# A change to a kernel

A Trainium2 kernel in raw Bass. Each change is traced through the code before it is run; then its result is given, and at the end why.

## The kernel

This version passes the check below. Parts that the changes do not touch are left out, as marked.

~~~python
import concourse.bass as bass
from concourse import mybir
from contextlib import ExitStack
fp32 = mybir.dt.float32
bf16 = mybir.dt.bfloat16
i32 = mybir.dt.int32
ALU = mybir.AluOpType
ACT = mybir.ActivationFunctionType
AX = mybir.AxisListType
P = 128
D = 64
H = 4
C = H * D
K = 8
# ... lines 15 to 18 left out
GD = 8
GB = P // GD
GT = 3
REL = 12
# ... lines 23 to 28 stand in the diff
CODE = 1024
EXACT = 256
RANGE = 60.0
# ... lines 32 to 36 left out
class Sizes:
    def __init__(self, nodes, edges):
        self.N, self.E = nodes, edges
        self.NB = -(-nodes // (P * BC)) * BC
        self.HB = self.NB + 1
        self.NG = 2 * -(-edges // (2 * P * K))
# ... lines 43 to 48 left out
        first = self.NG // 2 // NR_BUF * NR_BUF
        self.groups = (first, self.NG - first)
# ... lines 51 to 56 left out
        self.GC = self.NB * GD
# ... lines 58 to 62 left out
    def up(self):
        self.n += 1
        return self.n
def span(a, w):
    return slice(a, a + w) if isinstance(a, int) else bass.ds(a, w)
def wait(eng, semaphore, value):
    if not isinstance(value, int) or value > 0:
        eng.wait_ge(semaphore, value)
def rounds(eng, n, emit, start=0):
    if n - start > 0:
        emit(start)
    if n - start > 2:
        with eng.Fori(start + 1, n - 1) as i:
            emit(i)
    if n - start > 1:
        emit(n - 1)
# ... lines 79 to 84 left out
def paired_parts(eng, counts, emit):
    first = 0
    for h, n in enumerate(counts):
        def two(i, first=first, h=h):
# ... lines 89 to 93 left out
def before(i, j, depth, width):
    return (j - depth, i + 1) if j >= depth else (j - depth + width, i)
# ... lines 96 to 99 left out
        ins = eng.activation(dist[:, k, :], iota, ACT.Abs, bias=minus(k))
# ... lines 101 to 103 left out
def gnn_kernel(nc, x, src, dst, ea, W, att, bias, gamma, beta, W1, b1, W2, b2, out):
    z = Sizes(x.shape[0], src.shape[0])
    NB, HB = z.NB, z.HB
# ... lines 107 to 112 left out
    def sb(ctx, name, shape, dt, side=None):
        return ctx.enter_context(nc.sbuf_tensor(own(name), shape, dt, side=side))
    def ps(ctx, name, shape, dt):
        return ctx.enter_context(nc.psum_tensor(own(name), shape, dt))
    def sem(ctx, name):
        if ctx not in stages:
            stages[ctx] = []
            ctx.callback(give_back, ctx)
        stages[ctx].append(nc.alloc_semaphore(own(name)))
        return stages[ctx][-1]
# ... lines 123 to 125 left out
    with top:
        m = {"x_in": x}
        m["rows"] = [nc.dram_tensor(f"rows{h}", (P * n, RW), fp32).ap() for h, n in enumerate(z.TTR)]
        m["rows_d"] = nc.dram_tensor("rows_d", (P * z.TTD, 2), fp32).ap()
# ... lines 130 to 136 stand in the diff
        m["io128"] = sb(top, "io128", [P, P], fp32)
        m["io128b"] = sb(top, "io128b", [P, P], bf16)
        m["pidx"] = sb(top, "pidx", [P, 1], fp32)
# ... lines 140 to 142 left out
        m["onesb"] = sb(top, "onesb", [P, P], bf16)
# ... lines 144 to 157 left out
            m["ioc"] = sb(lists, "ioc", [P, z.GC], fp16)
# ... lines 159 to 161 left out
            m["codes"] = sb(lists, "codes", [P, z.NR], fp32)
# ... lines 163 to 199 left out
def key_stage(nc, z, m, sb, ps, sem, x, src, dst):
    NB, HB, NG, T = z.NB, z.HB, z.NG, z.NG * K
    with ExitStack() as ctx:
        key = sb(ctx, "key", [P, 2, T], i32)
# ... lines 204 to 231 left out
        sided = sb(ctx, "sided", [P, T], bf16)
        cum = sb(ctx, "cum", [P, 2, HB], fp32)
        blank = sb(ctx, "blanktail", [P, 5 * UT, RW], fp32)
        flatb = sb(ctx, "flatb", [P, T], bf16)
# ... lines 236 to 239 left out
        third = sb(ctx, "third", [P, 1], i32)
        gone = sb(ctx, "gone", [1, 2, HB], fp32)
# ... lines 242 to 249 stand in the diff
        made = sem(ctx, "made")
        cleared = sem(ctx, "cleared")
# ... lines 252 to 272 left out
        body = (NG - 1) * P * K
        cut = z.groups[0] * K
        def load_keys(eng, to, a, base):
            full, tail = (z.rem - base) // K, (z.rem - base) % K
            eng.dma_start(to[:, 0:T - K].rearrange("p (g k) -> p g k", k=K),
                          a[base:base + body].rearrange("(g p k) -> p g k", p=P, k=K)).then_inc(loaded, 16)
# ... lines 279 to 282 left out
            if tail:
                eng.dma_start(to[full:full + 1, T - K:T - K + tail],
                              a[base + body + full * K:z.E].rearrange("(o k) -> o k", o=1)).then_inc(loaded, 16)
# ... lines 286 to 289 left out
        def _(eng):
# ... lines 291 to 293 left out
            eng.dma_start(flat[0:rows_flat, 0:T], rows).then_inc(flat_in, 16)
            eng.dma_start(flat[rows_flat:rows_flat + 1, 0:tail_flat], tail).then_inc(flat_in, 16)
            with nc.allow_non_contiguous_dma(reason="one number of each row"):
                eng.dma_start(flat[0:rows_flat - 1, T:T + 1], rows[1:rows_flat, 0:1]).then_inc(flat_in, 16)
                eng.dma_start(flat[rows_flat - 1:rows_flat, T:T + 1], tail[:, 0:1]).then_inc(flat_in, 16)
# ... lines 299 to 314 left out
        def _(eng):
# ... lines 316 to 326 left out
            eng.dma_start(m["pairs"][0:NG * P * K, :].rearrange("(g p k) c -> p g (k c)", p=P, k=K),
                          pair[:, :, :].rearrange("p (g k) c -> p g (k c)", k=K)).then_inc(pairs_out, 16)
# ... lines 329 to 331 left out
        def _(eng):
            eng.memset(key[:, :, :], NB * P).then_inc(cleared, 1)
            eng.memset(m["xn"][:, :, :], 0.0).then_inc(cleared, 1)
            eng.memset(none[:, :, :], -1.0).then_inc(cleared, 1)
# ... lines 336 to 350 left out
            eng.memset(m["onesb"][:, :], 1.0).then_inc(made, 1)
# ... lines 352 to 369 left out
        def _(eng):
            eng.wait_ge(made, 9)
            c = Count()
            eng.tensor_scalar(m["ident"][:, :], m["io128"][:, :], m["pidx"][:, 0:1], None,
                              ALU.is_equal).then_inc(v, c.up() and 1)
            eng.tensor_scalar(m["identb"][:, :], m["io128"][:, :], m["pidx"][:, 0:1], None,
                              ALU.is_equal).then_inc(v, c.up() and 1)
            eng.tensor_scalar(m["tri"][:, :], m["io128"][:, :], m["pidx"][:, 0:1], None,
                              ALU.is_gt).then_inc(v, c.up() and 1)
            for n, q in enumerate((0, P - 1)):
                eng.tensor_scalar(pick[:, n, :], m["onesf"][:, :], m["pidx"][:, 0:1], float(q), ALU.mult,
                                  ALU.is_equal).then_inc(v, c.up() and 1)
# ... lines 382 to 388 left out
            eng.tensor_scalar(lean[:, :], m["io128"][:, 0:HB], -1.0, 0.5, ALU.mult, ALU.add).then_inc(leaning, 1)
            eng.wait_ge(flat_in, 64)
            eng.tensor_scalar(flatl[:, :], flat[:, 0:T], EXACT - 1, None, ALU.bitwise_and).then_inc(v, c.up() and 1)
            eng.tensor_scalar(eighth[:, :], flat[:, 0:T], 3, None, ALU.arith_shift_right).then_inc(v, c.up() and 1)
# ... lines 393 to 395 left out
            eng.tensor_tensor(order[:, :], flat[:, 0:T], flat[:, 1:T + 1], ALU.is_gt).then_inc(v, c.up() and 1)
            eng.wait_ge(v, c.n)
            eng.tensor_reduce(disorder[:, :], order[:, :], AX.X, ALU.add).then_inc(v, c.up() and 1)
            eng.tensor_scalar(rel[:, :], eighth[:, :], base8[:, 0:1], None, ALU.subtract).then_inc(v, c.up() and 1)
            eng.tensor_scalar(from8[:, :], m["io128"][:, 0:REL], base8[:, 0:1], 1.0, ALU.add,
                              ALU.add).then_inc(v, c.up() and 1)
            eng.wait_ge(v, c.n)
            eng.tensor_scalar(from8[:, :], from8[:, :], float(CODE), None, ALU.mult).then_inc(v, c.up() and 1)
            eng.tensor_scalar(beyond[:, :], rel[:, T - 1:T], float(REL), None, ALU.is_ge).then_inc(v, c.up() and 1)
# ... lines 405 to 409 left out
            eng.tensor_tensor(each8[:, 1:REL], upto[:, 1:REL], upto[:, 0:REL - 1], ALU.subtract).then_inc(v, c.up() and 1)
# ... lines 411 to 415 left out
                eng.tensor_scalar(steps8[j % 2][:, :], m["codes"][:, :], from8[:, j:j + 1], each8[:, j:j + 1],
                                  ALU.is_ge, ALU.mult).then_inc(step_made[j % 2], 1)
            eng.wait_ge(loaded, 16 * loads)
            eng.tensor_scalar(tmp[:, :, :], key[:, :, :], 7, None, ALU.arith_shift_right).then_inc(v, c.up() and 1)
# ... lines 420 to 423 left out
            eng.tensor_scalar(tmp[:, :, :], key[:, :, :], P - 1, None, ALU.bitwise_and).then_inc(v, c.up() and 1)
            eng.tensor_scalar(neg[:, :, :], key[:, :, :], float(NB * P), float(-P), ALU.is_ge,
                              ALU.mult).then_inc(v, c.up() and 1)
            for n in range(2):
                eng.tensor_scalar(m[("src", "dst")[n]][:, :], key[:, n, :], float(z.N - 1), None,
# ... lines 429 to 433 left out
            eng.tensor_tensor(m["lo"][:, :], tmp[:, 1, :], neg[:, 1, :], ALU.add).then_inc(v, c.up() and 1)
            eng.scalar_tensor_tensor(m["ends"][:, :, 0], tmp[:, 0, :], -1.0, neg[:, 0, :], ALU.mult,
                                     ALU.subtract).then_inc(v, c.up() and 1)
# ... lines 437 to 442 stand in the diff
            eng.wait_ge(v, c.n)
            eng.scalar_tensor_tensor(neg[:, 1, :], tmp[:, 0, :], float(CODE), tmp[:, 1, :], ALU.mult,
                                     ALU.add).then_inc(v, c.up() and 1)
            eng.wait_ge(v, c.n)
            eng.tensor_tensor(pair[:, :, 1], neg[:, 0, :], neg[:, 1, :], ALU.add).then_inc(pairs_ready, 1)
# ... lines 448 to 451 left out
            eng.tensor_tensor(wide[:, :], pse[1][:, 0:NG], wide[:, :], ALU.subtract).then_inc(v, c.up() and 1)
# ... lines 453 to 457 left out
            eng.tensor_scalar(widest[:, :], widest[:, :], float(WIN), None, ALU.is_ge).then_inc(v, c.up() and 1)
# ... lines 459 to 467 left out
            eng.tensor_tensor(many8[:, 0:z.NR - 1], startf[:, 1:z.NR], startf[:, 0:z.NR - 1],
                              ALU.subtract).then_inc(v, c.up() and 1)
# ... lines 470 to 472 left out
            eng.tensor_scalar(full8[:, :], full8[:, :], float(GT * P), None, ALU.is_gt).then_inc(v, c.up() and 1)
# ... lines 474 to 485 left out
            eng.tensor_tensor(cnt[:, :, 0:HB - 1], cum[:, :, 0:HB - 1], cum[:, :, 1:HB],
                              ALU.subtract).then_inc(v, c.up() and 1)
            eng.tensor_copy(cnt[:, :, HB - 1:HB], cum[:, :, HB - 1:HB]).then_inc(v, c.up() and 1)
            eng.wait_ge(v, c.n)
            eng.tensor_scalar(cnti[:, :, :], cnt[:, :, :], float(P * UT - 1), None, ALU.add).then_inc(v, c.up() and 1)
# ... lines 491 to 499 left out
            for h in range(2):
                eng.tensor_scalar(gone[:, h, :], uni[0:1, h, :], 0.0, None, ALU.is_equal).then_inc(v, c.up() and 1)
                eng.tensor_scalar(spare[:, h, :], m["io128"][0:1, 0:HB], float(z.NUH[h] + 1), None,
                                  ALU.add).then_inc(v, c.up() and 1)
            eng.wait_ge(v, c.n)
            eng.tensor_tensor(spare[:, :, :], spare[:, :, :], incl[0:1, 0:2, :], ALU.subtract).then_inc(v, c.up() and 1)
# ... lines 506 to 510 left out
            eng.tensor_tensor(cnt[:, :, :], incl[:, :, :], uni[:, :, :], ALU.subtract).then_inc(v, c.up() and 1)
            eng.wait_ge(v, c.n)
            eng.tensor_scalar(m["base"][:, 0:2, :], cnt[:, :, :], float(P * UT), None, ALU.mult).then_inc(v, c.up() and 1)
            for n in range(2):
                eng.tensor_tensor(cmp[:, n, :, :], uidx[:, :, None].to_broadcast([P, z.UC, HB]),
                                  incl[:, n, None, :].to_broadcast([P, z.UC, HB]), ALU.is_ge).then_inc(v, c.up() and 1)
# ... lines 517 to 520 left out
            eng.tensor_scalar(blki[:, :, :], blkf[:, :, :], float(NB), None, ALU.min).then_inc(blk_ready, 1)
# ... lines 522 to 541 left out
def tally_stage(nc, z, m, sb, ps, sem):
    HB, NG = z.HB, z.NG
    with ExitStack() as ctx:
# ... lines 545 to 571 left out
        def _(eng):
# ... lines 573 to 576 left out
            def one_hots(i):
                for j in range(2):
                    wait(eng, oh_used[j], i)
                    eng.tensor_tensor(oh[j][:, :].rearrange("p (k h) -> p k h", h=HB),
                                      m["io50"][:, None, :].to_broadcast([P, K, HB]),
                                      m["hi_dst"][:, span((2 * i + j) * K, K)][:, :, None].to_broadcast([P, K, HB]),
                                      ALU.is_equal).then_inc(oh_ready[j], 1)
# ... lines 584 to 596 left out
            eng.tensor_scalar(blki[:, :], blkf[:, :], float(z.NB), None, ALU.min).then_inc(blk_ready, 1)
        @block.tensor
        def _(eng):
            def counts(i, first=False, last=False):
                for j in range(2):
                    eng.wait_ge(oh_ready[j], i + 1)
                    eng.matmul(psc[:, 0:K * HB], m["onesb"][:, :], oh[j][:, :], start=(first and j == 0),
                               stop=(last and j == 1), skip_group_check=True).then_inc(oh_used[j], 1)
# ... lines 605 to 610 left out
def spread_stage(nc, z, m, sb, ps, sem, ea):
    NB, HB, NG = z.NB, z.HB, z.NG
    PW = PARTS * WIN
    LO = C + D
    with ExitStack() as ctx:
        rows = [sb(ctx, f"rowS{s}", [P, K, RW], fp32) for s in range(NR_BUF)]
        idx = [sb(ctx, f"idx{s}", [P, K], i32) for s in range(NR_BUF)]
        oh = [sb(ctx, f"ohr{j}", [P, K + 1, HB], bf16) for j in range(2)]
        ranks = sb(ctx, "ranks", [P, K, HB], fp32)
        eaS = [sb(ctx, f"eaS{j}", [P, K, D], fp32) for j in range(2)]
        eaT = [sb(ctx, f"eaT{j}", [P, K // 2, P], fp32) for j in range(2)]
        low = [sb(ctx, f"low{j}", [P, K * P], bf16) for j in range(2)]
# ... lines 623 to 631 stand in the diff
        psr = ps(ctx, "psr", [P, 512], fp32)
        psa = [ps(ctx, f"psa{r}", [P, 512], fp32) for r in range(2)]
        cleared, v, begun = sem(ctx, "ohpad"), sem(ctx, "v_spread"), sem(ctx, "scatter_begun")
        ea_in = [sem(ctx, f"ea_in{j}") for j in range(2)]
        ea_kept = sem(ctx, "ea_kept")
        sent = [sem(ctx, f"sent{s}") for s in range(NR_BUF)]
        low_in = [sem(ctx, f"low_in{j}") for j in range(2)]
        win_in = [sem(ctx, f"win_in{j}") for j in range(2)]
        pair_in, cols_made, built, copied = ([sem(ctx, f"{n}{q}") for q in range(GQ)] for n in (
            "pair_in", "cols_made", "built", "copied"))
        oh_ready, ohT_made, ranked, summed, idx_ready, turned_ready, evacuated = (sem(ctx, n) for n in (
            "oh_ready", "ohT_made", "ranked", "summed", "idx_ready", "turned_ready", "evacuated"))
# ... lines 644 to 649 stand in the diff
        ea_g = ea[0:(NG - 1) * P * K, :].rearrange("(g p k) d -> g p k d", p=P, k=K)
        last = ea[(NG - 1) * P * K:z.E, :]
        low_g = m["dlow"].rearrange("p t -> (p t)").rearrange("(g o e) -> g o e", o=1, e=P * K)
        def step(b, s):
            return NR_BUF * b + s
        def later(b, s, d):
            return b + (s + d) // NR_BUF, (s + d) % NR_BUF
        def ea_landed(b, s):
            t = step(b, s)
            short = isinstance(t, int) and t == NG - 1 and full
            return (turns(b, s) + 1) * 16 + (16 if short else 0)
        def exists(b, s):
            return not isinstance(b, int) or step(b, s) < NG
        def dense(b):
            return not isinstance(b, int) or b < NB
        def turns(b, s):
            return NR_BUF // 2 * b + s // 2
        def closes(b, s):
            return s == 1 and (not isinstance(b, int) or 0 < b <= NB)
        def by_half(eng, emit):
# ... lines 670 to 675 stand in the diff
        @block.sync
        def _(eng):
            def load_ea(b, s):
                t = step(b, s)
# ... lines 680 to 692 left out
            def load_low(b, s):
                j = s % 2
                t = step(b, s)
                wait(eng, ohT_made, t - 1)
                a = low_g[t] if isinstance(t, int) else low_g[bass.ds(t, 1)].rearrange("a o e -> (a o) e")
                eng.dma_start(low[j][0:PW, :], a.to_broadcast([PW, P * K])).then_inc(low_in[j], 16)
            def load_window(b, s):
                j = s % 2
                t = step(b, s)
                d = eng.value_load(m["dst"][0:1, span(t * K, 1)], min_val=0, max_val=z.N - 1)
                wait(eng, pre_ready[1], t - 1)
                eng.dma_start(win[j][0:PW, :], m["ptab"][bass.ds(d * PARTS, PW), :]).then_inc(win_in[j], 16)
# ... lines 705 to 712 stand in the diff
                near, two = later(b, s, 1), later(b, s, 2)
                if exists(*two):
                    load_ea(*two)
                    load_low(*two)
                more = dense(near[0])
                if more:
                    load_pairs(*near, 0)
                    load_pairs(*near, 1)
                if exists(*two):
                    load_window(*two)
                if more:
                    load_pairs(*near, 2)
                    load_pairs(*near, 3)
            def blocks(b):
                for s in range(NR_BUF):
                    body(b, s)
# ... lines 729 to 737 left out
        def _(eng):
# ... lines 739 to 751 left out
            def blocks(b, h):
                for s in range(NR_BUF):
                    scatter(b, s, h)
            by_half(eng, blocks)
            after(eng, scatter)
            for s in range(NR_BUF):
                eng.wait_ge(sent[s], (NG + NR_BUF - 1 - s) // NR_BUF * 16 * K)
        @block.vector
        def _(eng):
            steps = 2
            def hots(b, s):
# ... lines 763 to 765 left out
                eng.tensor_tensor(
                    oh[j][:, 0:K, :], m["io50"][:, None, :].to_broadcast([P, K, HB]),
                    m["hi_src"][:, span(t * K, K)][:, :, None].to_broadcast([P, K, HB]),
                    ALU.is_equal).then_inc(oh_ready, 1)
            def windows(b, s):
                j = s % 2
                t = step(b, s)
                eng.wait_ge(low_in[j], (turns(b, s) + 1) * 16)
                wait(eng, pre_ready[1], t - 1)
                eng.tensor_scalar(ohT[j][0:PW, :, :].rearrange("p l k -> p (l k)"), low[j][0:PW, :],
                                  m["wsc"][0:PW, span(t, 1)], None, ALU.is_equal).then_inc(ohT_made, 1)
            def rank(b, s, h, between):
# ... lines 778 to 787 left out
                own(eng.tensor_tensor(
                    ranks[:, :, :], psr[:, 0:K * HB].rearrange("p (k h) -> p k h", h=HB),
                    m["base"][:, h, None, :].to_broadcast([P, K, HB]), ALU.add), 0)
                if closes(b, s):
                    eng.wait_ge(deg_ready, b)
# ... lines 793 to 795 left out
                own(eng.tensor_tensor(ranks[:, :, :], ranks[:, :, :], oh[j][:, 0:K, :], ALU.mult), 1)
                assert count.n == steps
                with nc.allow_low_precision(reason="one whole number under 2**24 in each sum"):
# ... lines 799 to 819 stand in the diff
                        column(b, s, 1, k)
                rank(b, s, h, between)
                if dense(b):
                    column(b, s, 1, 2)
                    adj(b, s, 2)
                if exists(*nxt):
                    hots(*nxt)
# ... lines 827 to 843 stand in the diff
            def keep(b, s, q, u):
                t = step(b, s)
                r = q % 2
                if s == 0 and q == 0:
                    if isinstance(b, int):
# ... lines 849 to 855 stand in the diff
            def softplus(b, s, h):
                t = step(b, s)
                eng.wait_ge(pre_ready[h], t + 1)
# ... lines 859 to 865 left out
            def evacuate(b, s):
                t = step(b, s)
# ... lines 868 to 873 left out
            def body(b, s, u=None):
                nxt = later(b, s, 1)
                if u is not None:
                    keep(b, s, 0, u)
                softplus(b, s, 0)
                if u is not None:
                    keep(b, s, 1, u)
                softplus(b, s, 1)
                if exists(*nxt):
                    evacuate(*nxt)
                if u is not None:
                    keep(b, s, 2, u)
                    keep(b, s, 3, u)
                    if s == NR_BUF - 1:
                        for q in range(GQ):
                            eng.wait_ge(copied[q], step(b, s) + 1)
                        to = m["adj"][b] if isinstance(b, int) else m["adj"][bass.ds(b, 1)].rearrange("o p c -> (o p) c")
                        eng.dma_start(to, cnts[u][:, :, :, :].rearrange("p s g d -> p (s g d)")).then_inc(stored[u], 16)
# ... lines 892 to 906 left out
        def _(eng):
            def turn(b, s):
                t = step(b, s)
# ... lines 910 to 914 left out
            def count(b, s, u):
                j = s % 2
                t = step(b, s)
# ... lines 918 to 929 stand in the diff
                for d in range(1, K + 1):
                    mm = eng.matmul(psr[:, d * HB:(K + 1) * HB], m["onesb"][:, :],
                                    oh[j][:, 0:K + 1 - d, :].rearrange("p k h -> p (k h)"),
                                    start=False, stop=(d == K), skip_group_check=True)
                mm.then_inc(ranked, 1)
            def product(b, s, h):
                j = s % 2
                t = step(b, s)
                eng.wait_ge(evacuated, t + 1)
                wait(eng, exp_done[h], t)
                for a in range(2):
                    for q in range(2):
                        eng.matmul(pre[h][:, q, a * C:(a + 1) * C], eaT[j][q * D:(q + 1) * D, 2 * h + a, :],
                                   m["W2d"][q * D:(q + 1) * D, :], start=(a == 0), stop=False, skip_group_check=True)
                eng.wait_ge(ohT_made, t + 1)
                eng.wait_ge(win_in[j], (turns(b, s) + 1) * 16)
                for a in range(2):
                    for q in range(2):
                        mm = eng.matmul(pre[h][:, q, a * C:(a + 1) * C], ohT[j][0:PW, :, 4 * h + 2 * a + q],
                                        win[j][0:PW, :], start=False, stop=True, skip_group_check=True)
                mm.then_inc(pre_ready[h], 1)
            def adj(b, s, q):
                t = step(b, s)
                r = q % 2
                o, c = before(t, q, 2, GQ)
# ... lines 955 to 961 stand in the diff
                nxt = later(b, s, 1)
                if u is not None:
                    adj(b, s, 0)
                product(b, s, 0)
                if u is not None:
                    adj(b, s, 1)
                product(b, s, 1)
                if exists(*nxt):
                    turn(*nxt)
                if u is not None:
                    adj(b, s, 2)
                if exists(*nxt):
                    count(*nxt, (after_u if u is None else u if s < NR_BUF - 1 else 1 - u))
                if u is not None:
                    adj(b, s, 3)
# ... lines 977 to 989 left out
def sort_stage(nc, z, m, sb, ps, sem):
    HB, NG, T = z.HB, z.NG, z.NG * K
    n_sort = NG // 2
    with ExitStack() as ctx:
# ... lines 994 to 1006 left out
        cleared, lob_ready, deg_ready = sem(ctx, "ohpadD"), sem(ctx, "lob_ready"), sem(ctx, "deg_readyD")
# ... lines 1008 to 1038 left out
        def _(eng):
            steps = 6
            def hots(i, j):
                g = (2 * i + j) * K
                wait(eng, oh_used[j], i)
                eng.tensor_tensor(
                    oh[j][:, 0:K, :], m["io50"][:, None, :].to_broadcast([P, K, HB]),
                    m["hi_dst"][:, span(g, K)][:, :, None].to_broadcast([P, K, HB]),
                    ALU.is_equal).then_inc(oh_ready[j], 1)
                eng.tensor_tensor(
                    ohlo[j][:, :, :], m["io128b"][:, None, :].to_broadcast([P, K, P]),
                    lob[:, span(g, K)][:, :, None].to_broadcast([P, K, P]),
                    ALU.is_equal).then_inc(oh_ready[j], 1)
            def rank(i, j):
                g = (2 * i + j) * K
                step = Count()
                def own(ins):
                    ins.then_inc(v, step.up() and 1)
                    eng.wait_ge(v, (i * 2 + j) * steps + step.n)
# ... lines 1058 to 1069 left out
                eng.tensor_scalar(lane[:, :], posi[:, :], P - 1, None, ALU.bitwise_and).then_inc(v, step.up() and 1)
# ... lines 1071 to 1083 left out
            eng.wait_ge(deg_ready, 1)
            eng.tensor_copy(m["deg"][:, :], psd[:, 0:z.NB])
        @block.tensor
        def _(eng):
            def products(i):
                for j in range(2):
                    eng.wait_ge(oh_ready[j], (i + 1) * 2)
                    wait(eng, summed[j], i)
                    eng.matmul(psr[j][:, 0:(K + 1) * HB], m["tri"][:, :],
                               oh[j][:, :, :].rearrange("p k h -> p (k h)"), start=True, stop=False,
                               skip_group_check=True)
# ... lines 1095 to 1106 left out
            eng.matmul(psd[:, 0:HB], m["onesb"][:, :], oh[0][:, K, :], start=False, stop=True,
                       skip_group_check=True).then_inc(deg_ready, 1)
def chunk_transform(nc, z, ctx, sb, ps, sem, m, name, source, w_sb, w_dma, cols, finish, each=None, set_up=None):
# ... lines 1110 to 1115 left out
    copied, turned, turned_sb, times, finished, w_in, begun = (
        sem(ctx, f"{name}_{s}") for s in ("copied", "turned", "evac", "times", "finished", "w_in", "begun"))
    block = ctx.enter_context(nc.Block())
    first = 4
# ... lines 1120 to 1141 left out
    def _(eng):
        def chunk(i):
            wait(eng, turned, i)
            eng.activation(xc[:, :, :].rearrange("p b d -> p (b d)"),
                           source[:, :, :].rearrange("p b d -> p (b d)")[:, span(i * BC * D, BC * D)],
                           ACT.Copy).then_inc(copied, 1)
# ... lines 1148 to 1150 left out
            eng.activation(xT[:, first * P:BC * P], psT[1][0:D, 0:(BC - first) * P], ACT.Copy).then_inc(turned_sb, 1)
        over(eng, chunk)
    @block.tensor
    def _(eng):
        def chunk(i):
            eng.wait_ge(copied, i + 1)
# ... lines 1157 to 1177 left out
def table_stage(nc, z, m, sb, ps, sem, W):
    HB = z.HB
    with ExitStack() as ctx:
# ... lines 1181 to 1192 left out
        def finish(eng, i, psW, finished):
# ... lines 1194 to 1205 left out
            for q, w in enumerate(widths):
                eng.tensor_tensor(flat(part[:, q * per:q * per + w], w), flat(psW[q][:, 0:w], w), cols(0, q, w),
                                  ALU.subtract).then_inc(v, 1)
# ... lines 1209 to 1212 left out
            for q, w in enumerate(widths):
                eng.tensor_tensor(flat(part[:, q * per:q * per + w], w), flat(part[:, q * per:q * per + w], w),
                                  cols(1, q, w), ALU.subtract).then_inc(v, 1)
# ... lines 1216 to 1246 left out
def half_stage(nc, z, m, sb, ps, sem, att):
    HB, NU = z.HB, z.NU
    n_it = NU // BU
    with ExitStack() as ctx:
# ... lines 1251 to 1282 left out
        def _(eng):
# ... lines 1284 to 1288 left out
            def body(i, h):
                for j in range(BU):
                    wait(eng, sp_read[j], i)
                    eng.dma_start(buf[j][:, :, 0, :], tiles(i, j, h)).then_inc(row_in[j], 16)
            paired_parts(eng, z.its, body)
        @block.gpsimd
        def _(eng):
            def body(i, h):
                for j in range(BU):
                    o, c = before(i, j, PRE, BU)
                    eng.wait_ge(row_in[j], (i + 1) * 16)
                    wait(eng, o_turned[o], c)
                    eng.sem_inc(keeping, 1)
                    eng.tensor_scalar(one[j % PRE][:, 1, :], m["io128b"][:, :], buf[j][:, 1, 0, C + D:C + D + 1], 0.0,
                                      ALU.add, ALU.is_equal).then_inc(second_ready[j], 1)
                    eng.tensor_copy(m["nloA"][:, span((i * BU + j) * UT, UT)], buf[j][:, :, 0, C + D])
                    o, c = before(i, j, 2, BU)
                    wait(eng, x_turned[o], c)
                    eng.sem_inc(keeping, 1)
                    eng.tensor_copy(eaC[j % 2][:, :, :], buf[j][:, :, 0, C:C + D]).then_inc(ea_kept[j], 1)
            paired_parts(eng, z.its, body)
        @block.vector
        def _(eng):
# ... lines 1312 to 1316 left out
                eng.tensor_scalar(one[q][:, 0, :], m["io128b"][:, :], buf[j][:, 0, 0, C + D:C + D + 1], 0.0,
                                  ALU.add, ALU.is_equal).then_inc(one_ready[j], 1)
# ... lines 1319 to 1333 left out
            def body(i, h):
                for j in range(BU):
                    if not (last(i) and j + PRE >= BU):
                        places(*seg(i, j + PRE, BU))
                    finish(i, j)
                eng.wait_ge(sp_read[BU - 1], i + 1)
                w = BU * UT
                eng.tensor_copy(m["alpha"][:, :, span(i * w, w)],
                                sums[:, :].rearrange("p (t h) -> p h t", h=H)).then_inc(kept, 1)
# ... lines 1343 to 1347 left out
        def _(eng):
# ... lines 1349 to 1365 left out
            def body(i, h):
                for j in range(BU):
                    if not (last(i) and j + 2 >= BU):
                        evacuate(*seg(i, j + 2, BU))
                    if not (last(i) and j + 1 >= BU):
                        softplus(*seg(i, j + 1, BU))
# ... lines 1372 to 1377 left out
        def _(eng):
# ... lines 1379 to 1404 left out
            def body(i, h):
                for j in range(BU):
                    b = eng.value_load(m["blkS"][0:1, 0, span(i * BU + j, 1)], min_val=0, max_val=HB - 1)
                    if not (last(i) and j + 1 >= BU):
                        turn(*seg(i, j + 1, BU))
                    product(i, j, b)
# ... lines 1411 to 1413 left out
def edge_stage(nc, z, m, sb, ps, sem, att, W):
    HB, NU = z.HB, z.NU
    n_it = NU // BU
    with ExitStack() as ctx:
# ... lines 1418 to 1453 left out
        def _(eng):
# ... lines 1455 to 1470 left out
            def body(i, h):
                for j in range(BU):
                    store(i, j, h)
                    if not last(i):
                        load(i + 1, j, h)
# ... lines 1476 to 1493 left out
        def _(eng):
# ... lines 1495 to 1499 left out
                eng.tensor_scalar(one[q][:, 0, :], m["io128b"][:, :], buf[j][:, 0, 2 * D:2 * D + 1], 0.0,
                                  ALU.add, ALU.is_equal).then_inc(one_ready[j], 1)
# ... lines 1502 to 1522 left out
            def body(i, h):
                for j in range(BU):
                    if not (last(i) and j + PRE >= BU):
                        places(*seg(i, j + PRE, BU))
                    finish(i, j)
                eng.wait_ge(sp_read[BU - 1], i + 1)
                w = BU * UT
                eng.tensor_copy(m["alpha"][:, :, span(i * w, w)],
                                sums[:, :].rearrange("p (t h) -> p h t", h=H)).then_inc(kept, 1)
# ... lines 1532 to 1536 left out
        def _(eng):
# ... lines 1538 to 1562 left out
            def body(i, h):
                for j in range(BU):
                    if not (last(i) and j + PRE >= BU):
                        places(*seg(i, j + PRE, BU))
                    if not (last(i) and j + 2 >= BU):
                        evacuate(*seg(i, j + 2, BU))
                    if not (last(i) and j + 1 >= BU):
                        softplus(*seg(i, j + 1, BU))
# ... lines 1571 to 1578 left out
        def _(eng):
# ... lines 1580 to 1591 left out
            def product(i, j, b):
# ... lines 1593 to 1596 left out
                for k in range(UT):
                    xt = xeT[q][:, k * P:(k + 1) * P]
                    eng.matmul(pre[j % PRE][:, k, 1, :], xt, Wsb[:, :], start=True, stop=True)
                    eng.matmul(pre[j % PRE][:, k, 0, :], xt[D:2 * D, :], Wsb[D:2 * D, :], start=True, stop=False,
                               skip_group_check=True)
# ... lines 1602 to 1606 left out
            def body(i, h):
                for j in range(BU):
                    b = eng.value_load(m["blkS"][0:1, 0, span(i * BU + j, 1)], min_val=0, max_val=HB - 1)
                    if not (last(i) and j + 1 >= BU):
                        turn(*seg(i, j + 1, BU))
                    product(i, j, b)
# ... lines 1613 to 1774 left out
                        ins = eng.tensor_scalar(pick[:, h, :], m["io128"][:, :], loA[:, span(t, 1)],
                                                A[:, h, span(t, 1)], ALU.is_equal, ALU.mult)
# ... lines 1777 to 1786 left out
                    eng.tensor_scalar(hot[:, :], m["io128"][:, :], loA[:, span(t, 1)], None,
                                      ALU.is_equal).then_inc(hot_ready, 1)
# ... lines 1789 to 1842 left out
def message_stage(nc, z, m, sb, ps, sem):
    n_it = z.NU // BU
    with ExitStack() as ctx:
# ... lines 1846 to 1851 left out
        lanes = sb(ctx, "lanes", [P, BU * UT], fp32)
# ... lines 1853 to 1878 left out
        def _(eng):
            def second(i, h):
                wait(eng, second_ready[BU - 1], i)
                eng.sem_inc(placing, 1)
                eng.tensor_copy(lanes[:, :], m["nloA"][:, span(i * BU * UT, BU * UT)]).then_inc(lanes_kept, 1)
                wait(eng, oj_used[WEIGHED[-1]], i)
                eng.sem_inc(placing, 1)
                eng.tensor_copy(heads[:, :, :], m["alpha"][:, :, span(i * BU * UT, BU * UT)]).then_inc(heads_kept, 1)
                eng.wait_ge(lanes_kept, i + 1)
                eng.wait_ge(heads_kept, i + 1)
                for j in range(BU):
                    if j in WEIGHED:
                        eng.wait_ge(oj_in[j], (i + 1) * 16)
                    wait(eng, summed[j], i)
                    eng.sem_inc(placing, 1)
                    if j in WEIGHED:
                        eng.tensor_tensor(msg[j][:, :, 0:C].rearrange("p k (h d) -> p k h d", h=H), oj[j][:, :, :, :],
                                          heads[:, :, j * UT:(j + 1) * UT].rearrange("p h t -> p t h")[:, :, :, None]
                                          .to_broadcast([P, UT, H, D]), ALU.mult).then_inc(oj_used[j], 1)
                    else:
                        eng.tensor_scalar(one[j][:, 1, :], m["io128"][:, :], lanes[:, j * UT + 1:j * UT + 2], 0.0,
                                          ALU.add, ALU.is_equal).then_inc(second_ready[j], 1)
            paired_parts(eng, z.its, second)
        @block.scalar
        def _(eng):
# ... lines 1904 to 1910 left out
            def body(i, h):
                for j in range(BU):
                    if not (last(i) and j + 1 >= BU):
                        away(*seg(i, j + 1, BU))
                    eng.wait_ge(dist_ready, i * BU + j + 1)
                    n = UT if j in WEIGHED else 1
                    eng.activation(one[j % ND][:, 0:n, :], dist[j % ND][:, 0:n, :], ACT.Relu, bias=1.0,
                                   scale=-1.0).then_inc(one_ready[j], 1)
                    eng.copy(msg[j % ND][:, :, C:C + H],
                             m["alpha"][:, :, span((i * BU + j) * UT, UT)].rearrange("p h t -> p t h"))\
                       .then_inc(weights_ready[j], 1)
# ... lines 1922 to 1924 left out
        def _(eng):
# ... lines 1926 to 1942 left out
            def body(i, h):
                for j in range(BU):
                    b = eng.value_load(m["blkS"][0:1, 0, span(i * BU + j, 1)], min_val=0, max_val=z.HB - 1)
                    if not (last(i) and j + 2 >= BU):
                        product(*seg(i, j + 2, BU))
                    add(i, j, b)
# ... lines 1949 to 1995 left out
    NB, n_it = z.NB, z.NB // BC
# ... lines 1997 to 2161 left out
def conv_stage(nc, z, m, sb, ps, sem, b1, w, b2, out):
    NB, n_it = z.NB, z.NB // BC
    PW = (BC // 2) * P
    OPEN = 4
    with ExitStack() as ctx:
# ... lines 2167 to 2240 left out
        def _(eng):
# ... lines 2242 to 2270 left out
            def first(i):
                for j in range(BC):
                    block_sum(0, i, j)
                    if not isinstance(i, int) or i > 0:
                        if j == 1:
                            turn(i - 1)
                        if j == 3:
                            transform(i - 1)
            def second(i):
                for j in range(BC):
                    block_sum(1, i, j)
# ... lines 2282 to 2413 left out
def gather_stage(nc, z, m, sb, ps, sem, n):
    n_it = z.NUD // BU
    with ExitStack() as ctx:
# ... lines 2417 to 2429 left out
        def bodies(eng, emit):
            def pair(i):
# ... lines 2432 to 2441 left out
        def _(eng):
            eng.wait_ge(rd_in, 16)
            def emit(i, a):
                for j in range(BU):
                    wait(eng, got[a * BU + j], i * 16 * UT)
                t = (2 * i + a) * BU * UT
                eng.copy(idx[a][:, :], rd[:, span(t, BU * UT), 0].bitcast(i32)).then_inc(idx_ready[a], 1)
            bodies(eng, emit)
        @block.gpsimd
        def _(eng):
            eng.memset(m["agg"][:, :, :], 0.0).then_inc(cleared, 1)
            eng.wait_ge(wrote, 16)
            def emit(i, a):
                eng.wait_ge(idx_ready[a], i + 1)
                for j in range(BU):
                    s = a * BU + j
                    wait(eng, summed[s], i)
                    eng.sem_inc(begun, 1)
                    for k in range(UT):
                        eng.indirect_dma_start(
                            out=g[s][:, k, :], out_offset=None, in_=m["gtab"][n],
                            in_offset=bass.IndirectOffsetOnAxis(ap=idx[a][:, j * UT + k:j * UT + k + 1], axis=0))\
                           .then_inc(got[s], 16)
            bodies(eng, emit)
        @block.vector
        def _(eng):
# ... lines 2468 to 2475 left out
                    eng.tensor_scalar(one[q][:, k, :], m["io128"][:, :],
                                      rd[:, span(t, 1), 1],
                                      None, ALU.is_equal).then_inc(one_ready[s], 1)
# ... lines 2479 to 2487 left out
            def emit(i, a):
                for j in range(BU):
                    places(i, a, j)
                    add(i, a, j)
            bodies(eng, emit)
        @block.tensor
        def _(eng):
            def emit(i, a):
                for j in range(BU):
                    s, q = a * BU + j, j % 2
                    o, c = before(i, s, BU, NS)
                    eng.wait_ge(one_ready[s], (i + 1) * UT)
                    eng.wait_ge(got[s], (i + 1) * 16 * UT)
                    wait(eng, added[o], c)
                    for k in range(UT):
                        mm = eng.matmul(psg[j][:, 0:D], one[q][:, k, :], g[s][:, k, :], start=(k == 0),
                                        stop=(k == UT - 1))
                    mm.then_inc(summed[s], 1)
            bodies(eng, emit)
def close_stage(nc, z, m, sb, ps, sem, n, b, out):
    NB = z.NB
# ... lines 2509 to 2563 left out
~~~

## The check

Each version is built for the chip and then run in the instruction-level simulator with its race detector on. The run must end, and the outputs must be finite and agree with the reference within bounds. A version can fail by a data race, a semaphore race, a deadlock, NaN or inf, wrong values, a read of memory that it has not written, or a refusal by the build. The simulator fills memory that was never written with NaN and refuses most reads of bytes that still belong to an earlier tile. The race detector takes semaphore waits and drains, with what follows from them, as order. Queue order serves between TensorE's matmuls and transposes, except in the row-tile case below; on another engine it does not order a compute instruction's write after an earlier compute instruction's read, whatever the distance. It also counts as data races, when nothing orders them, two engines on one PSUM bank and 32-partition quadrant, reads included; two matmuls from different row tiles of one tiling mode into one bank and quadrant; and two Pool instructions in which different Q7 cores both read or both write the same 16 partitions, the cores being counted from each operand's start partition. A wait on an engine's compute instruction covers its earlier compute instructions. Most reads of SBUF or PSUM bytes last written under another tensor's name are refused, padding included.

## Change 1, to the kernel above

~~~diff
--- before.py
+++ after.py
@@ -23,6 +23,7 @@
 WIN = 42
 PARTS = 3
 EARLY = 2
+FIELDS = 3
 RW = C + D + 2
 NR_BUF = 4
 GQ = GB // NR_BUF
@@ -130,7 +131,7 @@
         m["ptab"] = nc.dram_tensor("ptab", (HB * P * PARTS, C), bf16).ap()
         m["dlow"] = nc.dram_tensor("dlow", (P, z.NG * K), bf16).ap()
         m["blk"] = nc.dram_tensor("blk", (3, P * z.UC), i32).ap()
-        m["pairs"] = nc.dram_tensor("pairs", (z.NG * P * K + GT * P, 2), fp32).ap()
+        m["pairs"] = nc.dram_tensor("pairs", (z.NG * P * K + GT * P, FIELDS), fp32).ap()
         m["adj"] = nc.dram_tensor("adj", (NB, P, NB * P), bf16).ap()
         m["gtab"] = [nc.dram_tensor(f"gtab{n}", (NB * P, D), fp32).ap() for n in range(2)]
         m["io50"] = sb(top, "io50", [P, HB], bf16)
@@ -242,8 +243,8 @@
         spare = sb(ctx, "spare", [1, 2, HB], fp32)
         thirdf = sb(ctx, "thirdf", [P, 1], fp32)
         widest = sb(ctx, "widest", [P, 1], fp32)
-        pair = sb(ctx, "pair", [P, T, 2], fp32)
-        none = sb(ctx, "none", [P, GT, 2], fp32)
+        pair = sb(ctx, "pair", [P, T, FIELDS], fp32)
+        none = sb(ctx, "none", [P, GT, FIELDS], fp32)
         psq = [ps(ctx, f"psq{n}", [P, 512], fp32) for n in range(2)]
         psc = ps(ctx, "psc", [P, 512], fp32)
         pse = [ps(ctx, f"pse{n}", [P, 512], fp32) for n in range(2)]
@@ -437,6 +438,7 @@
             eng.tensor_copy(m["ends"][:, :, 1].bitcast(i32), m["dst"][:, :]).then_inc(v, c.up() and 1)
             eng.wait_ge(v, c.n)
             eng.tensor_copy(pair[:, :, 0], m["ends"][:, :, 0]).then_inc(v, c.up() and 1)
+            eng.tensor_scalar(pair[:, :, 2], key[:, 1, :], float(CODE // GD), None, ALU.mult).then_inc(v, c.up() and 1)
             eng.tensor_scalar(tmp[:, 0, :], key[:, 1, :], 3, None, ALU.arith_shift_right).then_inc(v, c.up() and 1)
             eng.tensor_scalar(tmp[:, 1, :], key[:, 1, :], GD - 1, None, ALU.bitwise_and).then_inc(v, c.up() and 1)
             eng.tensor_scalar(neg[:, 0, :], m["hi_src"][:, :], float(GD), None, ALU.mult).then_inc(v, c.up() and 1)
@@ -623,9 +625,11 @@
         ohT = [sb(ctx, f"ohT{j}", [P, P, K], bf16) for j in range(2)]
         win = [sb(ctx, f"win{j}", [P, C], bf16) for j in range(2)]
         lg = [sb(ctx, f"lgS{h}", [P, 2, 2 * C], fp32) for h in range(2)]
-        pair = [sb(ctx, f"pairS{q}", [P, GT, 2], fp32) for q in range(GQ)]
-        one_s = [sb(ctx, f"one_s{r}", [P, GT, P], bf16) for r in range(2)]
-        one_c = [sb(ctx, f"one_c{r}", [P, GT, z.GC], bf16) for r in range(2)]
+        pair = [sb(ctx, f"pairS{j}", [P, GQ, GT, FIELDS], fp32) for j in range(2)]
+        lanes = sb(ctx, "lanesS", [P, GQ, GD], fp32)
+        hotd = [sb(ctx, f"hotd{u}", [P, GT, NR_BUF, GQ, GD], bf16) for u in range(2)]
+        one_s = [sb(ctx, f"one_s{q}", [P, GT, P], bf16) for q in range(GQ)]
+        one_c = [sb(ctx, f"one_c{q}", [P, GT, z.GC], bf16) for q in range(GQ)]
         cnts = [sb(ctx, f"cnts{u}", [P, NB, GB, GD], bf16) for u in range(2)]
         turned = ps(ctx, "turnedS", [P, K // 2, P], fp32)
         pre = [ps(ctx, f"preS{h}", [P, 2, 2 * C], fp32) for h in range(2)]
@@ -644,6 +648,7 @@
         pre_ready, exp_done, out_ready = ([sem(ctx, f"{n}S{h}") for h in range(2)] for n in (
             "pre_ready", "exp_done", "out_ready"))
         deg_ready = sem(ctx, "deg_ready")
+        lanes_made, hotd_made = sem(ctx, "lanes_made"), sem(ctx, "hotd_made")
         stored = [sem(ctx, f"adj_stored{u}") for u in range(2)]
         block = ctx.enter_context(nc.Block())
         full, tail = z.rem // K, z.rem % K
@@ -670,6 +675,18 @@
             cut = z.groups[0] // NR_BUF
             rounds(eng, cut, lambda b: emit(b, 0))
             rounds(eng, NB, lambda b: emit(b, 1), cut)
+        def by_half_in_twos(eng, emit):
+            cut = z.groups[0] // NR_BUF
+            assert cut % 2 == 1 and NB % 2 == 1
+            def first(i):
+                emit(2 * i, 0, 0)
+                emit(2 * i + 1, 0, 1)
+            def second(i):
+                emit(cut + 2 * i, 1, 1)
+                emit(cut + 2 * i + 1, 1, 0)
+            rounds(eng, cut // 2, first)
+            emit(cut - 1, 0, 0)
+            rounds(eng, (NB - cut) // 2, second)
         def after(eng, emit):
             for t in range(NR_BUF * NB, NG):
                 emit(t // NR_BUF, t % NR_BUF)
@@ -705,8 +722,9 @@
             def load_pairs(b, s, q):
                 t = step(b, s)
                 e = eng.value_load(m["startS"][0:1, span(t * GQ + q, 1)], min_val=0, max_val=NG * P * K)
-                wait(eng, cols_made[q], t)
-                eng.dma_start(pair[q][:, :, :].rearrange("p k c -> p (k c)"),
+                wait(eng, cols_made[q], t - 1)
+                wait(eng, hotd_made, t - 1)
+                eng.dma_start(pair[s % 2][:, q, :, :].rearrange("p k c -> p (k c)"),
                               m["pairs"][bass.ds(e, GT * P), :].rearrange("(p k) c -> p (k c)", k=GT))\
                    .then_inc(pair_in[q], 16)
             def body(b, s):
@@ -799,21 +817,31 @@
                     eng.tensor_reduce(idx[s][:, :], ranks[:, :, :], AX.X, ALU.add).then_inc(idx_ready, 1)
             def column(b, s, q, k):
                 t = step(b, s)
-                r = q % 2
                 if k == 0:
                     eng.wait_ge(pair_in[q], (t + 1) * 16)
-                    o, c = before(t, q, 2, GQ)
-                    wait(eng, built[o], c)
-                eng.tensor_scalar(one_c[r][:, k, :], m["ioc"][:, :], m["codes"][:, span(t * GQ + q, 1)],
-                                  pair[q][:, k, 1:2], ALU.add, ALU.is_equal)
-                ins = eng.tensor_scalar(one_s[r][:, k, :], m["io128b"][:, :], pair[q][:, k, 0:1], 0.0, ALU.add,
+                    wait(eng, built[q], t)
+                eng.tensor_scalar(one_c[q][:, k, :], m["ioc"][:, :], m["codes"][:, span(t * GQ + q, 1)],
+                                  pair[s % 2][:, q, k, 1:2], ALU.add, ALU.is_equal)
+                ins = eng.tensor_scalar(one_s[q][:, k, :], m["io128b"][:, :], pair[s % 2][:, q, k, 0:1], 0.0, ALU.add,
                                         ALU.is_equal)
                 if k == GT - 1:
                     ins.then_inc(cols_made[q], 1)
             def adj(b, s, q):
                 for k in range(GT):
                     column(b, s, q, k)
-            def body(b, s, h=1):
+            def lane_hots(b, s, u):
+                t = step(b, s)
+                if s == 0:
+                    wait(eng, deg_ready, b - 1)
+                for q in range(GQ):
+                    eng.wait_ge(cols_made[q], t + 1)
+                for k in range(GT):
+                    ins = eng.scalar_tensor_tensor(hotd[u][:, k, s, :, :],
+                                                   pair[s % 2][:, :, k, 2:3].to_broadcast([P, GQ, GD]),
+                                                   m["codes"][:, span(t * GQ, 1)], lanes[:, :, :], ALU.subtract,
+                                                   ALU.is_equal)
+                ins.then_inc(hotd_made, 1)
+            def body(b, s, h=1, u=0):
                 nxt = later(b, s, 1)
                 def between(k):
                     if dense(b):
@@ -827,17 +855,22 @@
                     windows(*nxt)
                 if dense(b):
                     adj(b, s, 3)
+                    lane_hots(b, s, u)
                 if dense(nxt[0]):
                     adj(*nxt, 0)
-            def blocks(b, h):
+            def blocks(b, h, u):
                 for s in range(NR_BUF):
-                    body(b, s, h)
+                    body(b, s, h, u)
+            for q in range(GQ):
+                eng.tensor_scalar(lanes[:, q, :], m["io128"][:, 0:GD], float(CODE // GD), float(q * CODE),
+                                  ALU.mult, ALU.add).then_inc(lanes_made, 1)
+            eng.wait_ge(lanes_made, GQ)
             for j in range(2):
                 eng.memset(oh[j][:, K, :], 0.0).then_inc(cleared, 1)
             hots(0, 0)
             windows(0, 0)
             adj(0, 0, 0)
-            by_half(eng, blocks)
+            by_half_in_twos(eng, blocks)
             after(eng, body)
         @block.scalar
         def _(eng):
@@ -849,7 +882,6 @@
                         wait(eng, stored[u], b // 2 * 16)
                     else:
                         eng.wait_ge(stored[u], (b - u) * 8)
-                    wait(eng, deg_ready, b - 1)
                 eng.wait_ge(built[q], t + 1)
                 eng.activation(cnts[u][:, :, GQ * s + q, :], psa[r][:, 0:z.GC].rearrange("p (t d) -> p t d", d=GD),
                                ACT.Copy).then_inc(copied[q], 1)
@@ -918,12 +950,11 @@
                 eng.wait_ge(oh_ready, t + 1)
                 wait(eng, summed, t)
                 if closes(b, s):
-                    for q in range(GQ):
-                        eng.wait_ge(copied[q], t - 1)
-                    for c in range(NB):
+                    eng.wait_ge(hotd_made, t - 1)
+                    for k in range(GT):
                         mm = eng.matmul(psr[:, (K + 1) * HB:(K + 1) * HB + 1],
-                                        cnts[1 - u][:, c, :, :].rearrange("p g d -> p (g d)"), m["onesb"][:, 0:1],
-                                        start=(c == 0), stop=(c == NB - 1), skip_group_check=True)
+                                        hotd[1 - u][:, k, :, :, :].rearrange("p s q d -> p (s q d)"),
+                                        m["onesb"][:, 0:1], start=(k == 0), stop=(k == GT - 1), skip_group_check=True)
                     mm.then_inc(deg_ready, 1)
                 eng.matmul(psr[:, 0:(K + 1) * HB], m["tri"][:, :], oh[j][:, :, :].rearrange("p k h -> p (k h)"),
                            start=True, stop=False, skip_group_check=True)
@@ -955,7 +986,7 @@
                 eng.wait_ge(cols_made[q], t + 1)
                 wait(eng, copied[o], c)
                 for k in range(GT):
-                    mm = eng.matmul(psa[r][:, 0:z.GC], one_s[r][:, k, :], one_c[r][:, k, :], start=(k == 0),
+                    mm = eng.matmul(psa[r][:, 0:z.GC], one_s[q][:, k, :], one_c[q][:, k, :], start=(k == 0),
                                     stop=(k == GT - 1))
                 mm.then_inc(built[q], 1)
             def body(b, s, u=None, after_u=1):
~~~

### Trace

1. The diff, hunk by hunk.
 - `FIELDS = 3`: DRAM `pairs`, key-stage `pair` and `none` widen from 2 to 3 columns.
 - Key stage: a new write of `pair[:, :, 2]`, equal to dst * 128.
 - Spread buffers: `pair` goes from four `[P, GT, 2]` (by q) to two `[P, GQ, GT, FIELDS]` (by step parity). `lanes` and `hotd[2]` are new. `one_s` and `one_c` go from two to four.
 - Semaphores `lanes_made` and `hotd_made` are new. `pair_in` stays one per q.
 - `by_half_in_twos` is new and replaces `by_half` on VectorE.
 - `load_pairs`: the wait `cols_made[q] >= t` becomes `>= t - 1`, with `hotd_made >= t - 1` added.
 - `column` waits on `built[q] >= t`; `lane_hots` is new.
 - ScalarE drops its `deg_ready` wait.
 - TensorE `count` multiplies `hotd[1 - u]` (GT matmuls) instead of `cnts[1 - u]` (NB matmuls).
 - TensorE `adj` indexes by q.

2. Key stage. `pair[:, :, 2]` is written on VectorE before a later `wait_ge(v, c.n)` and before the `pairs_ready` increment, so the store is ordered behind it. The memset of `none` takes the whole tile, and the source AP `pair[:, :, :]` carries three columns. Since `c` is a running count, the new increment shifts this engine's own waits with it. The values stay exact in fp32: a dst near 6272 gives about 803,000, below 2^24.

3. Are the lane codes right? `lanes[q, d] = 128*d + 1024*q`. Field 2 is `128*dst = 1024*(dst >> 3) + 128*(dst & 7)`. Subtracting `codes[t*GQ]`, which by its use in `one_c` is the group base 1024*4t, leaves `1024*q + 128*d` exactly for group 4t+q. At t=1, dst=45 gives 5760 - 4096 = 1664 = 1*1024 + 5*128, so q=1, d=5. Flattening `hotd` over (s q d) gives 4*4*8 = 128 columns in dst order, and 45 = 1*32 + 1*8 + 5. Rows beyond the group in a 384-row load belong to another q and do not match. The values hold.

4. Operands. `scalar_tensor_tensor` takes SBUF inputs starting at partition 0, a `[P,1]` fp32 scalar, and broadcasts a size-1 dim to `[P, GQ, GD]`. The output is bf16 0/1. `lanes` is written by four instructions and covered by `wait_ge(lanes_made, GQ)`. Each `hotd[u]` gets all k and all four s before it is read. Nothing is read unwritten here.

5. Loop parity. With an illustrative cut of 25 and NB of 49, `first` emits blocks 0..23 with u = 0,1 alternating, then block 24 has u=0. `second` emits 25 with u=1, 26 with u=0, up to 48 with u=0. TensorE closes block 49 with `after_u=1` and reads `hotd[0]`, which matches block 48. The exact sizes behind the asserts are not printed, so no build failure follows from them.

6. `hotd` reuse. Closing at t = 4b+1 waits for `hotd_made >= 4b`, which is all of block b-1. Overwriting at block b, s=0 waits for `deg_ready >= b-1`, which is the close that read block b-2. For b=2 it is value 1, the read of block 0. No cycle arises: `lane_hots(b-1, 3)` is issued before `rank(b, 1)` waits for `deg_ready`. The removed ScalarE wait guarded `cnts` against the old matmuls, which are gone.

7. `one_s[q]` and `one_c[q]`: `wait(eng, built[q], t)` means the matmuls of step t-1 on that buffer are complete. PSUM banks `psa[r]` keep their `copied` wait. This closes.

8. `pair[s % 2]` bytes. Load t overwrites the slot of step t-2. `cols_made[q] >= t-1` covers columns 0..t-2, and `hotd_made >= t-1` covers `lane_hots` 0..t-2. The data reuse is safe.

9. Does the shared `pair_in[q]` still identify its load? Every load does `.then_inc(pair_in[q], 16)`, and the reader does `eng.wait_ge(pair_in[q], (t + 1) * 16)`. Under the old `cols_made[q] >= t`, column(t-1) had run, so load t-1 had landed: at most one was in flight. Now at t=5, q=2 the issuer needs `cols_made[2] >= 4`, showing that columns 0..3 have run. Load 4 may still be in flight when load 5 is issued. VectorE then waits for `pair_in[2] >= 80`. The count stands at 64, and the remaining 16 can be a mixture from load 4 and load 5.

10. Do other waits of the sync queue order it? In body(4), `load_low` for step 6 waits `ohT_made >= 5`, which is `windows(4)`. That is issued on VectorE before `adj(4, 0)`. `hotd_made >= 4` is `lane_hots(3)`, also before `adj(4, 0)`. `load_window` for step 6 waits `pre_ready[1] >= 5`, which is product(4, 1) on TensorE. Its predecessors there are adj(4,0) and adj(4,1), so the columns for q=0,1 of step 4 are shown to have run, but only before the q=2,3 issues. VectorE's `adj(4, 2)` comes after column(4,1,2), and TensorE's `adj(4, 2)` after product(4,1). Nothing therefore proves load 4 of q=2 or q=3 complete when load 5 is issued.
 For q=0, load 5 is issued even before `load_window`, with only `windows(4)` and `lane_hots(3)` behind it. The left-out waits of `load_ea` concern `ea` buffers; a wait that the turn of step 4 is done would not prove its pair loads either, since that turn is in TensorE's body(3).

11. Queue order does not rescue this. The Trainium skill's page "DMA: Bandwidth & Descriptors" says that two in-flight DMAs sharing one semaphore can satisfy a wait before the earlier has fully landed, and asks for one semaphore per in-flight slot. The neighbouring `low_in[j]`, `win_in[j]` and `ea_in[j]` are split by parity; `pair_in` is split only by q while its data now has two slots. In the first trip, load 1 has both of its waits at value 0 and is free beside load 0 in the same way.

12. Weighing. Values, PSUM use, buffer reuse and the new `hotd` handshake hold. SBUF growth in the spread stage is about 8 KiB against an unprinted total. The fault met first should be the wait on `pair_in[q]`, which increments from two unordered DMAs can meet. It stems from missing ordering rather than a lucky timing, so the detector is expected to report it as a semaphore race.

Verdict before the run: it fails with a semaphore race (chance of passing: 8 in 100).

### Result

The version failed with a semaphore race.

~~~text
SemaphoreRace: SP (I-2504) increments semaphore 114:pair_in0 from 16 to 32 and is not ordered after DVE (I-4696)'s wait for it >= 16, which can be met by SP (I-2443) (incremented it to 16) and also by this update: on hardware the wait may pass after either.
~~~

## Trying a fix

Steps 9 and 11 found it. On pair_in0, SP I-2443 (0 to 16) is load 0 and I-2504 (16 to 32) load 1; DVE I-4696 waits for 16. Each q needs one semaphore per parity slot, counted by turns(b, s).

~~~diff
--- before.py
+++ after.py
@@ -642,6 +642,7 @@
         low_in = [sem(ctx, f"low_in{j}") for j in range(2)]
         win_in = [sem(ctx, f"win_in{j}") for j in range(2)]
-        pair_in, cols_made, built, copied = ([sem(ctx, f"{n}{q}") for q in range(GQ)] for n in (
-            "pair_in", "cols_made", "built", "copied"))
+        pair_in = [[sem(ctx, f"pair_in{j}_{q}") for q in range(GQ)] for j in range(2)]
+        cols_made, built, copied = ([sem(ctx, f"{n}{q}") for q in range(GQ)] for n in (
+            "cols_made", "built", "copied"))
         oh_ready, ohT_made, ranked, summed, idx_ready, turned_ready, evacuated = (sem(ctx, n) for n in (
             "oh_ready", "ohT_made", "ranked", "summed", "idx_ready", "turned_ready", "evacuated"))
@@ -727,5 +728,5 @@
                 eng.dma_start(pair[s % 2][:, q, :, :].rearrange("p k c -> p (k c)"),
                               m["pairs"][bass.ds(e, GT * P), :].rearrange("(p k) c -> p (k c)", k=GT))\
-                   .then_inc(pair_in[q], 16)
+                   .then_inc(pair_in[s % 2][q], 16)
             def body(b, s):
                 near, two = later(b, s, 1), later(b, s, 2)
@@ -819,5 +820,5 @@
                 t = step(b, s)
                 if k == 0:
-                    eng.wait_ge(pair_in[q], (t + 1) * 16)
+                    eng.wait_ge(pair_in[s % 2][q], (turns(b, s) + 1) * 16)
                     wait(eng, built[q], t)
                 eng.tensor_scalar(one_c[q][:, k, :], m["ioc"][:, :], m["codes"][:, span(t * GQ + q, 1)],
~~~

Load t now raises the semaphore last raised by load t-2, and its wait cols_made[q] >= t - 1 follows the column that waited for load t-2, so one load is in flight per semaphore. Four more semaphores are taken, out of an unprinted total. A left-out use of pair_in or a hidden fault in the new hotd path could still fail the run; the printed lines show neither, so passing is the likelier outcome. Chance of passing: 83 in 100.

The patched version passed the check.

The run confirms that two semaphores per q, one for each slot of `pair`, close the reported race in the simulator; the patched version was not run on a chip. The patch cures the fault. It adds no wait, keeps two loads of one q free to be in flight, and gives up four more semaphores. The pass also removes the forecast's doubts about their total and about the new `hotd` path, as far as this check goes.

## Why change 1 failed

By the settled reading of a wait for at least a count, an increment that the wait did not count, and that could meet it in place of one that it counted, must be ordered after that wait or after the increments that it counted. Load t + 1 was ordered after neither for the wait on load t. Before the change, `wait(eng, cols_made[q], t)` supplied the order: column t-1, and so its wait, came before load t.

A chip can be harmed too (not run): by the Trainium skill's page "DMA: Bandwidth & Descriptors", early engine completions of a second DMA can fill the count, so `column` could read bytes of load 0 that have not landed.

The trace in hindsight. The trace's forecast was right. Steps 9 and 11 decided it. Step 10 rightly checked the sync queue's other waits before relying on the fault, but its statement that the left-out waits of `load_ea` concern `ea` buffers rests on lines that are not printed. The patched version keeps `hotd`, the lane codes, the block parity and the new buffers, so its pass settles the size doubt of step 5 and the space doubt of step 12 for this check.

To carry over. When a DMA target gains a second slot and the issuer's wait drops from t to t - 1, check that each load's increment is still ordered after the reader's wait for the load before it, or after the increments which that wait counts. Where nothing else gives that order, split the completion semaphore by slot as well, and let the reader's count follow the turns of that slot.
